# A change to a kernel

A Trainium2 kernel in Tile. Each change is traced through the code before it is run; then its result is given, and at the end why.

## The inputs

The reference program's inputs, by name, type and shape:

~~~text
x: float32 [32, 256, 320]
ctx_2048: float32 [32, 77, 512]
L0_xattn_to_q_w: float32 [320, 320]
L0_xattn_to_k_w: float32 [512, 320]
L0_xattn_to_v_w: float32 [512, 320]
L0_xattn_to_k_object_w: float32 [512, 320]
L0_xattn_to_v_object_w: float32 [512, 320]
L0_xattn_to_k_others_w: float32 [512, 320]
L0_xattn_to_v_others_w: float32 [512, 320]
L0_xattn_to_k_ip_w: float32 [512, 320]
L0_xattn_to_v_ip_w: float32 [512, 320]
L0_xattn_to_out_w: float32 [320, 320]
L0_xattn_to_out_b: float32 [320]
L1_xattn_Wq: float32 [320, 320]
L1_xattn_Wk: float32 [320, 512]
L1_xattn_Wv: float32 [320, 512]
L1_xattn_Wk_ip: float32 [320, 512]
L1_xattn_Wv_ip: float32 [320, 512]
L1_xattn_Wo: float32 [320, 320]
L1_xattn_bo: float32 [320]
~~~

## The kernel

This version passes the check below.

~~~python
from contextlib import ExitStack
import numpy as np
import concourse.bacc as bacc
import concourse.bass as bass
import concourse.tile as tile
from concourse import mybir
from concourse._compat import with_exitstack
from concourse.bass_utils import run_bass_kernel_spmd
from concourse.masks import make_identity
F32 = mybir.dt.float32
AF = mybir.ActivationFunctionType
ALU = mybir.AluOpType
AX = mybir.AxisListType
B, S, C, CA, L = 32, 256, 320, 512, 77
HEADS, HD = 20, 16
P = 128
NB = 2
NT = NB * S
NX = 2 * NT + S
NP = B // NB
NG = 5
NKA = CA // P
SCALE = 1.0 / HD**0.5
AHEAD = 4
def units_in_order():
    order = [(p, 0) for p in range(AHEAD)]
    for p in range(NP):
        order.append((p, 1))
        if p + AHEAD < NP:
            order.append((p + AHEAD, 0))
    return order
@with_exitstack
def xattn_kernel(ctx: ExitStack, tc: tile.TileContext, xT, cT, weights, biases, outT):
    nc = tc.nc
    const = ctx.enter_context(tc.tile_pool(name="const", bufs=1))
    io = ctx.enter_context(tc.tile_pool(name="io", bufs=3))
    work = ctx.enter_context(tc.tile_pool(name="work", bufs=3))
    probs = ctx.enter_context(tc.tile_pool(name="probs", bufs=4))
    ps_s = ctx.enter_context(tc.tile_pool(name="ps_s", bufs=3, space=bass.MemoryType.PSUM))
    ps_x = ctx.enter_context(tc.tile_pool(name="ps_x", bufs=2, space=bass.MemoryType.PSUM))
    units = units_in_order()
    NU = len(units)
    xs, cs = {}, {}
    def load_x(p):
        x_sb = io.tile([P, NX], F32, tag="x", name=f"x_{p}", bufs=AHEAD + 4)
        nc.sync.dma_start(out=x_sb, in_=xT[p])
        xs[p] = x_sb
    def load_context(u):
        p = units[u][0]
        c_sb = cs[u] = io.tile([P, NKA, NB * L], F32, tag="c", name=f"c_{u}", bufs=3)
        nc.sync.dma_start(out=c_sb, in_=cT[:, p])
    w_sb = []
    def load_weights(layer):
        wq, wk, wv, wo = weights[layer]
        d = {}
        for name, src in (("k", wk), ("q", wq), ("v", wv), ("o", wo)):
            if name in "kv":
                d[name] = const.tile([P, NKA, C], F32, name=f"w{name}_{layer}")
                nc.sync.dma_start(out=d[name], in_=src.rearrange("(t p) n -> p t n", p=P))
                continue
            d[name] = const.tile([P, 2, C], F32, name=f"w{name}_{layer}")
            nc.sync.dma_start(out=d[name], in_=src[0 : 2 * P].rearrange("(t p) n -> p t n", p=P))
            part = d[name + "2"] = const.tile([P, NB, 2 * P], F32, name=f"w{name}2_{layer}")
            both = d[name + "22"] = const.tile([P, P], F32, name=f"w{name}22_{layer}")
            nc.gpsimd.memset(part, 0.0)
            nc.gpsimd.memset(both, 0.0)
            for b in range(NB):
                r = slice(64 * b, 64 * b + 64)
                nc.sync.dma_start(out=part[r, b, :], in_=src[2 * P : C, 0 : 2 * P])
                nc.sync.dma_start(out=both[r, r], in_=src[2 * P : C, 2 * P : C])
        bias = d["b"] = const.tile([P, 3], F32, name=f"b_{layer}")
        src = biases[layer]
        nc.sync.dma_start(
            out=bias[:, 0:2], in_=src[0 : 2 * P].rearrange("(t p) n -> p (t n)", p=P)
        )
        for b in range(NB):
            nc.sync.dma_start(out=bias[64 * b : 64 * b + 64, 2:3], in_=src[2 * P : C])
        w_sb.append(d)
    load_context(0)
    load_weights(0)
    for p in range(AHEAD):
        load_x(p)
    load_weights(1)
    ident = const.tile([P, P], F32, name="ident")
    make_identity(nc, ident)
    vpads, maxes = [], []
    for i in range(3):
        v = const.tile([P, NB, HEADS // 2, 2, 2, HD], F32, name=f"vpad_{i}")
        nc.gpsimd.memset(v, 1.0)
        vpads.append(v)
    for i in range(2):
        m = const.tile([P, NB, 2, P], F32, name=f"max_{i}")
        nc.gpsimd.memset(m, 0.0)
        maxes.append(m)
    ctx.enter_context(tc.manual_schedule())
    r32 = const.tile([P, 32], F32, name="r32")
    nc.vector.tensor_reduce(r32, ident.rearrange("p (j c) -> p c j", c=32), AX.X, ALU.add)
    masks = const.tile([P, 2], F32, name="masks")
    nc.vector.tensor_reduce(masks, r32.rearrange("p (e d) -> p e d", d=HD), AX.X, ALU.add)
    less = const.tile([P, 2], F32, name="less")
    for e in range(2):
        i = HD * (1 - e)
        nc.vector.tensor_scalar_mul(less[:, e : e + 1], r32[:, i : i + 1], -1.0)
    st = [{} for _ in units]
    def cols(t):
        return slice(t * NT, (t + 1) * NT) if t < 2 else slice(2 * NT, NX)
    def of_group(x, g):
        if g < 4:
            return x[:, (g // 2) * NT + (g % 2) * S : (g // 2) * NT + (g % 2 + 1) * S]
        return x[:, 2 * NT : NX]
    def project(ps, w, w2, w22, x, t):
        if t < 2:
            m = slice(t * P, (t + 1) * P)
            nc.tensor.matmul(ps, w[:, 0, m], x[:, 0:NT], start=True, stop=False)
            for b in range(NB):
                nc.tensor.matmul(
                    ps[:, b * S : (b + 1) * S], w2[:, b, m], x[:, 2 * NT : NX], start=False, stop=False
                )
            nc.tensor.matmul(ps, w[:, 1, m], x[:, NT : 2 * NT], start=False, stop=True)
            return
        for kc in range(2):
            for b in range(NB):
                nc.tensor.matmul(
                    ps[64 * b : 64 * b + 64, 0:S],
                    w[:, kc, 2 * P : C],
                    x[:, kc * NT + b * S : kc * NT + (b + 1) * S],
                    start=(kc == 0),
                    stop=False,
                )
        nc.tensor.matmul(ps[:, 0:S], w22, x[:, 2 * NT : NX], start=False, stop=True)
    def keys(u):
        p, layer = units[u]
        w, c_sb = w_sb[layer], cs[u]
        kT = st[u]["k"] = work.tile([P, 2, NG, L], F32, tag="kT", name=f"kT_{u}", bufs=3)
        ps = ps_x.tile([P, 512], F32, tag="x", name=f"psk_{u}")
        for t in range(2):
            for kc in range(NKA):
                nc.tensor.matmul(
                    ps[:, t * 2 * L : (t + 1) * 2 * L],
                    w["k"][:, kc, t * P : (t + 1) * P],
                    c_sb[:, kc, :],
                    start=(kc == 0),
                    stop=(kc == NKA - 1),
                )
        for kc in range(NKA):
            for b in range(NB):
                nc.tensor.matmul(
                    ps[64 * b : 64 * b + 64, 4 * L : 5 * L],
                    w["k"][:, kc, 2 * P : C],
                    c_sb[:, kc, b * L : (b + 1) * L],
                    start=(kc == 0),
                    stop=(kc == NKA - 1),
                )
        src = ps[:, 0 : NG * L].rearrange("p (g k) -> p g k", k=L)
        for e in range(2):
            nc.vector.tensor_scalar_mul(kT[:, e], src, masks[:, e : e + 1])
        kM = st[u]["km"] = work.tile([P, 2, NG, L], F32, tag="kM", name=f"kM_{u}", bufs=3)
        for e in range(2):
            nc.gpsimd.tensor_scalar_add(kM[:, e], kT[:, e], less[:, e : e + 1])
    def queries(u, t):
        p, layer = units[u]
        w = w_sb[layer]
        if t == 0:
            st[u]["q"] = [
                work.tile([P, NX], F32, tag=f"q{e}", name=f"q{e}_{u}", bufs=3) for e in range(2)
            ]
        ps = ps_x.tile([P, 512], F32, tag="x", name=f"psq_{u}_{t}")
        project(ps, w["q"], w["q2"], w["q22"], xs[p], t)
        n = NT if t < 2 else S
        q0, q1 = st[u]["q"]
        nc.scalar.copy(q0[:, cols(t)], ps[:, 0:n])
        if t == 2:
            nc.sync.dma_start(out=q1, in_=q0)
    def vals(u, b):
        p, layer = units[u]
        w, c_sb = w_sb[layer], cs[u]
        vpad = st[u]["v"] = vpads[u % 3]
        ps = ps_x.tile([P, 512], F32, tag="x", name=f"psv_{u}_{b}")
        for kc in range(NKA):
            nc.tensor.matmul(
                ps[:L, :C],
                c_sb[:, kc, b * L : (b + 1) * L],
                w["v"][:, kc, :],
                start=(kc == 0),
                stop=(kc == NKA - 1),
            )
        nc.scalar.copy(
            vpad[:L, b].rearrange("p r e a d -> p r (e a) d")[:, :, 0:4:3, :],
            ps[:L, :C].rearrange("p (r e d) -> p r e d", e=2, d=HD),
        )
    def maxima(u, g):
        q0, kT, mx = st[u]["q"][0], st[u]["k"], maxes[u % 2]
        t, b = (g // 2, g % 2) if g < 4 else (2, 0)
        q = of_group(q0, g)
        ps = [ps_s.tile([P, 2, 512], F32, tag="s", name=f"psm_{u}_{g}_{h}") for h in range(2)]
        for c in range(S // P):
            for j in range(4):
                r = slice(32 * j, 32 * j + 32)
                nc.tensor.matmul(
                    ps[j // 2][:, j % 2, c * 2 * L : (c + 1) * 2 * L],
                    q[r, c * P : (c + 1) * P],
                    kT[r, :, g, :],
                    start=True,
                    stop=True,
                )
        for h in range(2):
            nc.vector.tensor_reduce(
                mx[:, b].rearrange("p c (j i) -> p j c i", i=32)[
                    :, 2 * h : 2 * h + 2, :, 2 * t : 2 * t + 2
                ],
                ps[h][:, :, : 4 * L].rearrange("p j (c e k) -> p j c e k", e=2, k=L),
                AX.X,
                ALU.max,
            )
    def turn(u):
        mx = maxes[u % 2]
        ps = ps_x.tile([P, 512], F32, tag="x", name=f"pst_{u}")
        for b in range(NB):
            for c in range(S // P):
                i = (2 * b + c) * P
                nc.tensor.transpose(ps[:, i : i + P], mx[:, b, c, :], ident)
        mT = work.tile([P, NB, S], F32, tag="mT", name=f"mT_{u}", bufs=2)
        nc.scalar.copy(mT.rearrange("p b n -> p (b n)"), ps)
        rows = mT.rearrange("(j i) b n -> i j b n", i=32)
        for e in range(2):
            q = st[u]["q"][e].rearrange("(j i) n -> i j n", i=32)[HD * (1 - e)]
            for t in range(2):
                nc.sync.dma_start(out=q[:, cols(t)], in_=rows[2 * t + e].rearrange("j b n -> j (b n)"))
            nc.sync.dma_start(out=q[:, cols(2)], in_=rows[4 + e, :, 0])
    def scores(u, g):
        kM = st[u]["km"]
        ps = [ps_s.tile([P, 2, 512], F32, tag="s", name=f"pss_{u}_{g}_{h}") for h in range(2)]
        for e in range(2):
            q = of_group(st[u]["q"][e], g)
            for j in range(4):
                r = slice(32 * j, 32 * j + 32)
                nc.tensor.matmul(
                    ps[j // 2][:L, j % 2, e * S : (e + 1) * S], kM[r, e, g, :], q[r, :],
                    start=True, stop=True,
                )
        for h in range(2):
            pT = probs.tile([P, 2, 512], F32, tag="pT", name=f"pT_{u}_{g}_{h}")
            nc.scalar.activation(pT[:L], ps[h][:L], AF.Exp, scale=SCALE)
            st[u]["p", g, h] = pT
    def values(u, g):
        vpad = st[u]["v"]
        if g == 0:
            st[u]["o"] = work.tile([P, NX], F32, tag="oT", name=f"oT_{u}", bufs=2)
        po = ps_x.tile([P, 2, S], F32, tag="x", name=f"po_{u}_{g}")
        pTs = [st[u].pop(("p", g, h)) for h in range(2)]
        for e in range(2):
            for j in range(4):
                if g < 4:
                    b, pair = g % 2, 4 * (g // 2) + j
                else:
                    b, pair = j // 2, 8 + j % 2
                nc.tensor.matmul(
                    po[32 * j : 32 * j + 32, e, :],
                    vpad[:L, b, pair, e].rearrange("p a d -> p (a d)"),
                    pTs[j // 2][:L, j % 2, e * S : (e + 1) * S],
                    start=True,
                    stop=True,
                )
        turned = work.tile([P, 2 * (S + HD)], F32, tag="turned", name=f"turned_{u}_{g}", bufs=2)
        nc.vector.transpose(turned[:, 0 : 2 * S], po.rearrange("p e n -> p (e n)"))
        sums = turned[:, HD : 2 * S - HD].rearrange("p (e n) -> p e n", e=2)[:, :, 0 : S - HD : 32]
        inv = work.tile([P, 2, S // 32], F32, tag="inv", name=f"inv_{u}_{g}", bufs=2)
        nc.vector.reciprocal(inv, sums)
        outs = turned.rearrange("p (e n) -> p e n", e=2)[:, :, 0:S]
        outs = outs.rearrange("p e (q r) -> p e q r", r=32)[:, :, :, 0:HD]
        normal = work.tile([P, S // 32, 2, HD], F32, tag="normal", name=f"normal_{u}_{g}", bufs=2)
        nc.vector.tensor_tensor(
            normal.rearrange("p q e d -> p e q d"),
            outs,
            inv.unsqueeze(3).broadcast_to([P, 2, S // 32, HD]),
            ALU.mult,
        )
        nc.vector.transpose(of_group(st[u]["o"], g), normal.rearrange("p q e d -> p (q e d)"))
    def finish(u, t):
        p, layer = units[u]
        w, x_sb, oT = w_sb[layer], xs[p], st[u]["o"]
        ps = ps_x.tile([P, 512], F32, tag="x", name=f"psy_{u}_{t}")
        project(ps, w["o"], w["o2"], w["o22"], oT, t)
        n = NT if t < 2 else S
        nc.vector.scalar_tensor_tensor(
            x_sb[:, cols(t)], ps[:, 0:n], w["b"][:, t : t + 1], x_sb[:, cols(t)], ALU.add, ALU.add
        )
        if t < 2:
            return
        if layer == 1:
            nc.sync.dma_start(out=outT[p], in_=x_sb)
        st[u].clear()
    place = {}
    def at(slot, where, step):
        place.setdefault((slot, where), []).append(step)
    for u, (p, layer) in enumerate(units):
        s = NG * u
        if layer == 0 and p >= AHEAD:
            at(s - 17, "load", lambda p=p: load_x(p))
        if u > 0:
            at(s - 14, "load", lambda u=u: load_context(u))
        at(s - 10, "late", lambda u=u: keys(u))
        for t in range(3):
            at(s - 9 + t, "early", lambda u=u, t=t: queries(u, t))
        for b in range(NB):
            at(s - 6 + b, "early", lambda u=u, b=b: vals(u, b))
        for g in range(NG):
            at(s - 7 + g, "maxima", lambda u=u, g=g: maxima(u, g))
            at(s + g, "scores", lambda u=u, g=g: scores(u, g))
            at(s + g + 1, "values", lambda u=u, g=g: values(u, g))
        at(s - 2, "late", lambda u=u: turn(u))
        for t in range(3):
            at(s + NG + 1 + t, "late", lambda u=u, t=t: finish(u, t))
    order = ("load", "scores", "early", "maxima", "values", "late")
    for slot in range(min(s for s, _ in place), max(s for s, _ in place) + 1):
        for where in order:
            for step in place.get((slot, where), ()):
                step()
def to_columns(x):
    a = x.reshape(NP, NB, S, C).transpose(0, 3, 1, 2)
    main = a[:, : 2 * P].reshape(NP, 2, P, NT).transpose(0, 2, 1, 3).reshape(NP, P, 2 * NT)
    rest = a[:, 2 * P :].transpose(0, 2, 1, 3).reshape(NP, P, S)
    return np.concatenate([main, rest], axis=2)
def from_columns(y):
    main = y[:, :, : 2 * NT].reshape(NP, P, 2, NT).transpose(0, 2, 1, 3).reshape(NP, 2 * P, NB, S)
    rest = y[:, :, 2 * NT :].reshape(NP, NB, C - 2 * P, S).transpose(0, 2, 1, 3)
    a = np.concatenate([main, rest], axis=1)
    return np.ascontiguousarray(a.transpose(0, 2, 3, 1)).reshape(B, S, C)
def kernel(
    x,
    ctx_2048,
    L0_xattn_to_q_w,
    L0_xattn_to_k_w,
    L0_xattn_to_v_w,
    L0_xattn_to_k_object_w,
    L0_xattn_to_v_object_w,
    L0_xattn_to_k_others_w,
    L0_xattn_to_v_others_w,
    L0_xattn_to_k_ip_w,
    L0_xattn_to_v_ip_w,
    L0_xattn_to_out_w,
    L0_xattn_to_out_b,
    L1_xattn_Wq,
    L1_xattn_Wk,
    L1_xattn_Wv,
    L1_xattn_Wk_ip,
    L1_xattn_Wv_ip,
    L1_xattn_Wo,
    L1_xattn_bo,
):
    x, ctx = np.asarray(x), np.asarray(ctx_2048)
    arrays = {
        "xT": to_columns(x),
        "cT": ctx.reshape(NP, NB * L, NKA, P).transpose(3, 0, 2, 1),
        "wq0": np.asarray(L0_xattn_to_q_w),
        "wk0": np.asarray(L0_xattn_to_k_w),
        "wv0": np.asarray(L0_xattn_to_v_w),
        "wo0": np.asarray(L0_xattn_to_out_w),
        "b0": np.asarray(L0_xattn_to_out_b).reshape(C, 1),
        "wq1": np.asarray(L1_xattn_Wq).T,
        "wk1": np.asarray(L1_xattn_Wk).T,
        "wv1": np.asarray(L1_xattn_Wv).T,
        "wo1": np.asarray(L1_xattn_Wo).T,
        "b1": np.asarray(L1_xattn_bo).reshape(C, 1),
    }
    arrays = {f"in_{k}_dram": np.ascontiguousarray(v) for k, v in arrays.items()}
    nc = bacc.Bacc("TRN2", target_bir_lowering=False, num_devices=1)
    t = {
        k[3:-5]: nc.dram_tensor(k, v.shape, mybir.dt.from_np(v.dtype), kind="ExternalInput").ap()
        for k, v in arrays.items()
    }
    outT = nc.dram_tensor("out_0_dram", (NP, P, NX), F32, kind="ExternalOutput").ap()
    with tile.TileContext(nc) as tc:
        xattn_kernel(
            tc,
            t["xT"],
            t["cT"],
            [[t[f"w{n}{i}"] for n in "qkvo"] for i in range(2)],
            [t["b0"], t["b1"]],
            outT,
        )
    r = run_bass_kernel_spmd(nc, [arrays], core_ids=[0])
    return from_columns(r.results[0]["out_0_dram"])
~~~

## The check

Each version is built for the chip and then run in the instruction-level simulator with its race detector on. The run must end, and the outputs must be finite and agree with the reference within bounds. A version can fail by a data race, a semaphore race, a deadlock, NaN or inf, wrong values, a read of memory that it has not written, or a refusal by the build. The simulator fills memory that was never written with NaN and refuses most reads of bytes that still belong to an earlier tile. Tile gives a tile its slot at its first write; tiles of one tag take their slots in the order in which the code first writes them, while other ready work may be reordered; a deadlock over slots is found when the kernel is built. The race detector takes semaphore waits and drains, with what follows from them, as order. Queue order serves between TensorE's matmuls and transposes, except in the row-tile case below; on another engine it does not order a compute instruction's write after an earlier compute instruction's read, whatever the distance. It also counts as data races, when nothing orders them, two engines on one PSUM bank and 32-partition quadrant, reads included; two matmuls from different row tiles of one tiling mode into one bank and quadrant; and two Pool instructions in which different Q7 cores both read or both write the same 16 partitions, the cores being counted from each operand's start partition. A wait on an engine's compute instruction covers its earlier compute instructions. Most reads of SBUF or PSUM bytes last written under another tensor's name are refused, padding included.

## Change 1, to the kernel above

~~~diff
--- before.py
+++ after.py
@@ -35,11 +35,12 @@
     const = ctx.enter_context(tc.tile_pool(name="const", bufs=1))
     io = ctx.enter_context(tc.tile_pool(name="io", bufs=3))
     work = ctx.enter_context(tc.tile_pool(name="work", bufs=3))
-    probs = ctx.enter_context(tc.tile_pool(name="probs", bufs=4))
-    ps_s = ctx.enter_context(tc.tile_pool(name="ps_s", bufs=3, space=bass.MemoryType.PSUM))
-    ps_x = ctx.enter_context(tc.tile_pool(name="ps_x", bufs=2, space=bass.MemoryType.PSUM))
+    probs = ctx.enter_context(tc.tile_pool(name="probs", bufs=8))
+    psum = ctx.enter_context(tc.tile_pool(name="psum", bufs=8, space=bass.MemoryType.PSUM))
     units = units_in_order()
     NU = len(units)
+    def bank(name):
+        return psum.tile([P, 512], F32, tag="bank", name=name)
     xs, cs = {}, {}
     def load_x(p):
         x_sb = io.tile([P, NX], F32, tag="x", name=f"x_{p}", bufs=AHEAD + 4)
@@ -60,13 +61,12 @@
                 continue
             d[name] = const.tile([P, 2, C], F32, name=f"w{name}_{layer}")
             nc.sync.dma_start(out=d[name], in_=src[0 : 2 * P].rearrange("(t p) n -> p t n", p=P))
-            part = d[name + "2"] = const.tile([P, NB, 2 * P], F32, name=f"w{name}2_{layer}")
+            part = d[name + "2"] = const.tile([P, 2 * P], F32, name=f"w{name}2_{layer}")
             both = d[name + "22"] = const.tile([P, P], F32, name=f"w{name}22_{layer}")
-            nc.gpsimd.memset(part, 0.0)
             nc.gpsimd.memset(both, 0.0)
             for b in range(NB):
                 r = slice(64 * b, 64 * b + 64)
-                nc.sync.dma_start(out=part[r, b, :], in_=src[2 * P : C, 0 : 2 * P])
+                nc.sync.dma_start(out=part[r, :], in_=src[2 * P : C, 0 : 2 * P])
                 nc.sync.dma_start(out=both[r, r], in_=src[2 * P : C, 2 * P : C])
         bias = d["b"] = const.tile([P, 3], F32, name=f"b_{layer}")
         src = biases[layer]
@@ -102,22 +102,27 @@
         i = HD * (1 - e)
         nc.vector.tensor_scalar_mul(less[:, e : e + 1], r32[:, i : i + 1], -1.0)
     st = [{} for _ in units]
-    def cols(t):
-        return slice(t * NT, (t + 1) * NT) if t < 2 else slice(2 * NT, NX)
     def of_group(x, g):
         if g < 4:
             return x[:, (g // 2) * NT + (g % 2) * S : (g // 2) * NT + (g % 2 + 1) * S]
         return x[:, 2 * NT : NX]
-    def project(ps, w, w2, w22, x, t):
-        if t < 2:
-            m = slice(t * P, (t + 1) * P)
-            nc.tensor.matmul(ps, w[:, 0, m], x[:, 0:NT], start=True, stop=False)
+    def project(ps, w, w2, x):
+        for t in range(2):
             for b in range(NB):
-                nc.tensor.matmul(
-                    ps[:, b * S : (b + 1) * S], w2[:, b, m], x[:, 2 * NT : NX], start=False, stop=False
-                )
-            nc.tensor.matmul(ps, w[:, 1, m], x[:, NT : 2 * NT], start=False, stop=True)
-            return
+                r = slice(64 * b, 64 * b + 64)
+                nc.tensor.matmul(
+                    ps[t][b][:, 0:S], w2[r, t * P : (t + 1) * P], x[r, 2 * NT : NX],
+                    start=True, stop=False,
+                )
+        for t in range(2):
+            for kc in range(2):
+                for b in range(NB):
+                    i = kc * NT + b * S
+                    nc.tensor.matmul(
+                        ps[t][b][:, 0:S], w[:, kc, t * P : (t + 1) * P], x[:, i : i + S],
+                        start=False, stop=(kc == 1),
+                    )
+    def project_rest(ps, w, w22, x):
         for kc in range(2):
             for b in range(NB):
                 nc.tensor.matmul(
@@ -132,7 +137,7 @@
         p, layer = units[u]
         w, c_sb = w_sb[layer], cs[u]
         kT = st[u]["k"] = work.tile([P, 2, NG, L], F32, tag="kT", name=f"kT_{u}", bufs=3)
-        ps = ps_x.tile([P, 512], F32, tag="x", name=f"psk_{u}")
+        ps = bank(f"psk_{u}")
         for t in range(2):
             for kc in range(NKA):
                 nc.tensor.matmul(
@@ -157,25 +162,29 @@
         kM = st[u]["km"] = work.tile([P, 2, NG, L], F32, tag="kM", name=f"kM_{u}", bufs=3)
         for e in range(2):
             nc.gpsimd.tensor_scalar_add(kM[:, e], kT[:, e], less[:, e : e + 1])
-    def queries(u, t):
+    def queries(u):
         p, layer = units[u]
         w = w_sb[layer]
-        if t == 0:
-            st[u]["q"] = [
-                work.tile([P, NX], F32, tag=f"q{e}", name=f"q{e}_{u}", bufs=3) for e in range(2)
-            ]
-        ps = ps_x.tile([P, 512], F32, tag="x", name=f"psq_{u}_{t}")
-        project(ps, w["q"], w["q2"], w["q22"], xs[p], t)
-        n = NT if t < 2 else S
+        q0, _ = st[u]["q"] = [
+            work.tile([P, NX], F32, tag=f"q{e}", name=f"q{e}_{u}", bufs=3) for e in range(2)
+        ]
+        ps = [[bank(f"psq_{u}_{t}_{b}") for b in range(NB)] for t in range(2)]
+        project(ps, w["q"], w["q2"], xs[p])
+        for g in range(4):
+            nc.scalar.copy(of_group(q0, g), ps[g // 2][g % 2][:, 0:S])
+    def queries_rest(u):
+        p, layer = units[u]
+        w = w_sb[layer]
         q0, q1 = st[u]["q"]
-        nc.scalar.copy(q0[:, cols(t)], ps[:, 0:n])
-        if t == 2:
-            nc.sync.dma_start(out=q1, in_=q0)
+        ps = bank(f"psq_{u}_2")
+        project_rest(ps, w["q"], w["q22"], xs[p])
+        nc.scalar.copy(of_group(q0, 4), ps[:, 0:S])
+        nc.sync.dma_start(out=q1, in_=q0)
     def vals(u, b):
         p, layer = units[u]
         w, c_sb = w_sb[layer], cs[u]
         vpad = st[u]["v"] = vpads[u % 3]
-        ps = ps_x.tile([P, 512], F32, tag="x", name=f"psv_{u}_{b}")
+        ps = bank(f"psv_{u}_{b}")
         for kc in range(NKA):
             nc.tensor.matmul(
                 ps[:L, :C],
@@ -192,29 +201,28 @@
         q0, kT, mx = st[u]["q"][0], st[u]["k"], maxes[u % 2]
         t, b = (g // 2, g % 2) if g < 4 else (2, 0)
         q = of_group(q0, g)
-        ps = [ps_s.tile([P, 2, 512], F32, tag="s", name=f"psm_{u}_{g}_{h}") for h in range(2)]
+        ps = [bank(f"psm_{u}_{g}_{j}") for j in range(4)]
         for c in range(S // P):
             for j in range(4):
                 r = slice(32 * j, 32 * j + 32)
                 nc.tensor.matmul(
-                    ps[j // 2][:, j % 2, c * 2 * L : (c + 1) * 2 * L],
+                    ps[j][:, c * 2 * L : (c + 1) * 2 * L],
                     q[r, c * P : (c + 1) * P],
                     kT[r, :, g, :],
                     start=True,
                     stop=True,
                 )
-        for h in range(2):
+        for j in range(4):
+            i = 32 * j + 2 * t
             nc.vector.tensor_reduce(
-                mx[:, b].rearrange("p c (j i) -> p j c i", i=32)[
-                    :, 2 * h : 2 * h + 2, :, 2 * t : 2 * t + 2
-                ],
-                ps[h][:, :, : 4 * L].rearrange("p j (c e k) -> p j c e k", e=2, k=L),
+                mx[:, b, :, i : i + 2],
+                ps[j][:, : 4 * L].rearrange("p (c e k) -> p c e k", e=2, k=L),
                 AX.X,
                 ALU.max,
             )
     def turn(u):
         mx = maxes[u % 2]
-        ps = ps_x.tile([P, 512], F32, tag="x", name=f"pst_{u}")
+        ps = bank(f"pst_{u}")
         for b in range(NB):
             for c in range(S // P):
                 i = (2 * b + c) * P
@@ -225,29 +233,28 @@
         for e in range(2):
             q = st[u]["q"][e].rearrange("(j i) n -> i j n", i=32)[HD * (1 - e)]
             for t in range(2):
-                nc.sync.dma_start(out=q[:, cols(t)], in_=rows[2 * t + e].rearrange("j b n -> j (b n)"))
-            nc.sync.dma_start(out=q[:, cols(2)], in_=rows[4 + e, :, 0])
+                nc.sync.dma_start(out=q[:, t * NT : (t + 1) * NT], in_=rows[2 * t + e].rearrange("j b n -> j (b n)"))
+            nc.sync.dma_start(out=q[:, 2 * NT : NX], in_=rows[4 + e, :, 0])
     def scores(u, g):
         kM = st[u]["km"]
-        ps = [ps_s.tile([P, 2, 512], F32, tag="s", name=f"pss_{u}_{g}_{h}") for h in range(2)]
+        ps = [bank(f"pss_{u}_{g}_{j}") for j in range(4)]
         for e in range(2):
             q = of_group(st[u]["q"][e], g)
             for j in range(4):
                 r = slice(32 * j, 32 * j + 32)
                 nc.tensor.matmul(
-                    ps[j // 2][:L, j % 2, e * S : (e + 1) * S], kM[r, e, g, :], q[r, :],
+                    ps[j][:L, e * S : (e + 1) * S], kM[r, e, g, :], q[r, :],
                     start=True, stop=True,
                 )
-        for h in range(2):
-            pT = probs.tile([P, 2, 512], F32, tag="pT", name=f"pT_{u}_{g}_{h}")
-            nc.scalar.activation(pT[:L], ps[h][:L], AF.Exp, scale=SCALE)
-            st[u]["p", g, h] = pT
+        st[u]["p", g] = [probs.tile([P, 512], F32, tag="pT", name=f"pT_{u}_{g}_{j}") for j in range(4)]
+        for j in range(4):
+            nc.scalar.activation(st[u]["p", g][j][:L], ps[j][:L], AF.Exp, scale=SCALE)
     def values(u, g):
         vpad = st[u]["v"]
         if g == 0:
             st[u]["o"] = work.tile([P, NX], F32, tag="oT", name=f"oT_{u}", bufs=2)
-        po = ps_x.tile([P, 2, S], F32, tag="x", name=f"po_{u}_{g}")
-        pTs = [st[u].pop(("p", g, h)) for h in range(2)]
+        po = bank(f"po_{u}_{g}")
+        pT = st[u].pop(("p", g))
         for e in range(2):
             for j in range(4):
                 if g < 4:
@@ -255,14 +262,14 @@
                 else:
                     b, pair = j // 2, 8 + j % 2
                 nc.tensor.matmul(
-                    po[32 * j : 32 * j + 32, e, :],
+                    po[32 * j : 32 * j + 32, e * S : (e + 1) * S],
                     vpad[:L, b, pair, e].rearrange("p a d -> p (a d)"),
-                    pTs[j // 2][:L, j % 2, e * S : (e + 1) * S],
+                    pT[j][:L, e * S : (e + 1) * S],
                     start=True,
                     stop=True,
                 )
         turned = work.tile([P, 2 * (S + HD)], F32, tag="turned", name=f"turned_{u}_{g}", bufs=2)
-        nc.vector.transpose(turned[:, 0 : 2 * S], po.rearrange("p e n -> p (e n)"))
+        nc.vector.transpose(turned[:, 0 : 2 * S], po)
         sums = turned[:, HD : 2 * S - HD].rearrange("p (e n) -> p e n", e=2)[:, :, 0 : S - HD : 32]
         inv = work.tile([P, 2, S // 32], F32, tag="inv", name=f"inv_{u}_{g}", bufs=2)
         nc.vector.reciprocal(inv, sums)
@@ -276,42 +283,51 @@
             ALU.mult,
         )
         nc.vector.transpose(of_group(st[u]["o"], g), normal.rearrange("p q e d -> p (q e d)"))
-    def finish(u, t):
-        p, layer = units[u]
-        w, x_sb, oT = w_sb[layer], xs[p], st[u]["o"]
-        ps = ps_x.tile([P, 512], F32, tag="x", name=f"psy_{u}_{t}")
-        project(ps, w["o"], w["o2"], w["o22"], oT, t)
-        n = NT if t < 2 else S
+    def add(u, g, ps):
+        p, layer = units[u]
+        x = of_group(xs[p], g)
+        t = g // 2
         nc.vector.scalar_tensor_tensor(
-            x_sb[:, cols(t)], ps[:, 0:n], w["b"][:, t : t + 1], x_sb[:, cols(t)], ALU.add, ALU.add
-        )
-        if t < 2:
-            return
+            x, ps[:, 0:S], w_sb[layer]["b"][:, t : t + 1], x, ALU.add, ALU.add
+        )
+    def finish(u):
+        w = w_sb[units[u][1]]
+        ps = [[bank(f"psy_{u}_{t}_{b}") for b in range(NB)] for t in range(2)]
+        project(ps, w["o"], w["o2"], st[u]["o"])
+        for g in range(4):
+            add(u, g, ps[g // 2][g % 2])
+    def finish_rest(u):
+        p, layer = units[u]
+        w = w_sb[layer]
+        ps = bank(f"psy_{u}_2")
+        project_rest(ps, w["o"], w["o22"], st[u]["o"])
+        add(u, 4, ps)
         if layer == 1:
-            nc.sync.dma_start(out=outT[p], in_=x_sb)
+            nc.sync.dma_start(out=outT[p], in_=xs[p])
         st[u].clear()
     place = {}
     def at(slot, where, step):
         place.setdefault((slot, where), []).append(step)
     for u, (p, layer) in enumerate(units):
         s = NG * u
+        last = u == NU - 1
         if layer == 0 and p >= AHEAD:
-            at(s - 17, "load", lambda p=p: load_x(p))
+            at(s - 14, "load", lambda p=p: load_x(p))
         if u > 0:
-            at(s - 14, "load", lambda u=u: load_context(u))
-        at(s - 10, "late", lambda u=u: keys(u))
-        for t in range(3):
-            at(s - 9 + t, "early", lambda u=u, t=t: queries(u, t))
-        for b in range(NB):
-            at(s - 6 + b, "early", lambda u=u, b=b: vals(u, b))
+            at(s - 12, "load", lambda u=u: load_context(u))
+        at(s - 8, "full", lambda u=u: queries(u))
+        at(s - 7, "full", lambda u=u: keys(u))
+        at(s - 6, "full", lambda u=u: vals(u, 0))
+        at(s - 5, "full", lambda u=u: vals(u, 1))
+        at(s - 5, "full", lambda u=u: queries_rest(u))
         for g in range(NG):
-            at(s - 7 + g, "maxima", lambda u=u, g=g: maxima(u, g))
+            at(s - 6 + g, "maxima", lambda u=u, g=g: maxima(u, g))
             at(s + g, "scores", lambda u=u, g=g: scores(u, g))
             at(s + g + 1, "values", lambda u=u, g=g: values(u, g))
-        at(s - 2, "late", lambda u=u: turn(u))
-        for t in range(3):
-            at(s + NG + 1 + t, "late", lambda u=u, t=t: finish(u, t))
-    order = ("load", "scores", "early", "maxima", "values", "late")
+        at(s - 2, "full", lambda u=u: turn(u))
+        at(s + NG + 1, "full", lambda u=u: finish(u))
+        at(s + NG + (1 if last else 4), "full", lambda u=u: finish_rest(u))
+    order = ("load", "maxima", "scores", "values", "full")
     for slot in range(min(s for s, _ in place), max(s for s, _ in place) + 1):
         for where in order:
             for step in place.get((slot, where), ()):
~~~

### Trace

1. The hunks in order.
- Pools: `probs` goes to 8 bufs. `ps_s` and `ps_x` become one pool `psum`, tag "bank", 8 slots of [128,512] fp32.
- `load_weights`: `part` shrinks to [P,256], loses its memset, and is filled by two DMAs `part[r, :]`.
- `project`: now four banks `ps[t][b]`, opened by K=64 matmuls on rows `r`. `project_rest` holds the old t=2 branch; `cols` is removed.
- `keys`, `vals`, `turn`: PSUM tile from `bank`.
- `queries` splits into `queries` (groups 0-3) and `queries_rest` (group 4 and the DMA `q1 <- q0`).
- `maxima`, `scores`: four single banks, four reduces or activations, four `pT` tiles.
- `turn`: `cols(t)` written out as the same slices.
- `values`: `po` is a flat bank.
- `finish` splits into `add`, `finish`, `finish_rest`.
- Schedule: new slots, and the order `("load", "maxima", "scores", "values", "full")`.

2. Space. One tag of 8 × 2 KiB fills the 8 banks exactly. `pT` was 4 × 4 KiB and is now 8 × 2 KiB, the same 16 KiB. `part` halves. Nothing grows.

3. Does `part` keep unwritten bytes without the memset? `part[r, :]` for b = 0, 1 writes rows 0-63 and 64-127 over all 256 columns, so the tile is fully written before `w2[r, ...]` reads it. The Pool memset and its waits leave with no reader depending on them.

4. `project`. `ps[t][b][:, 0:S]` starts with `w2[r, t*P:(t+1)*P]` against `x[r, 2*NT:NX]`. `to_columns` puts batch b's channels 256-319 on rows 64b to 64b+63, and both operands start at partition 64b. The two row tiles write different banks, `ps[t][0]` and `ps[t][1]`. The later full-array matmuls are of another tiling mode, use `start=False`, and add `x[:, kc*NT + b*S : +S]`, which is batch b of channel block kc. Each bank has a single `start=True`. The copy target `of_group(q0, g)` is at column (g//2)·NT + (g%2)·S, which matches `ps[g//2][g%2]`. The projection is right.

5. `maxima` and `scores` layout. Each row tile j has its own bank `ps[j]`. The old output index was (j·32 + 2t, +2) inside `mx[:, b, c]`, and the new one is `i = 32*j + 2*t`, the same. The reduce reads columns 0-307, all written by c = 0, 1. `scores` writes `[:L, 0:512]` and the activation reads `[:L]`. `po[32j:32j+32, e*S:(e+1)*S]` covers the whole bank. All of these close.

6. Emission order of unit u, with s = 5u. Within one slot, "maxima" is traced before "full".
- s-8 full: `queries`.
- s-7 full: `keys`.
- s-6 maxima: g=0; full: `vals(u,0)`.
- s-5 maxima: g=1; full: `vals(u,1)`, then `queries_rest`.
- s-4, s-3, s-2 maxima: g = 2, 3, 4.
- s-2 full: `turn`.

`maxima(u,0)` needs `kT` (s-7) and group 0 of `q0` (s-8), both traced earlier. `maxima(u,4)` reads group 4, written at s-5. `turn` follows `maxima(u,4)` in the same slot because "full" comes last. The `q1` copy at s-5 follows all five group writes and precedes `turn`'s row overwrites at s-2. For u=0 the slots run -8 to -2 in the same order.

7. Does layer 1 read `x` before layer 0 has added to it? The units are (0,0),(1,0),(2,0),(3,0),(0,1),(4,0),(1,1),(5,0),(2,1),(6,0),(3,1),(7,0),(4,1),… with (p,1) at 4+2p for p ≤ 11, (p+4,0) at 5+2p, and (12..15,1) at 28..31.
- p=0: layer 0 at u=0. `finish` is at slot 6 and `finish_rest` at slot 9; `queries(4)` is at 12.
- p=4: u=5 and u=12, seven units apart.
- p=15: layer 0 at u=27 (s=135), `finish_rest` at 144; `queries(31)` at 155-8 = 147.

The smallest gap is 4 units, which gives s+9 < s+12. `project` in `queries` reads the group 4 columns as well, and these are updated at s+9, in time. This suspicion closes with three slots to spare.

8. `finish` and `finish_rest` against `values`. `values(u,4)` is at s+5 and `finish` at s+6, so all of `oT` is written. Both read `oT`, not `x`, so the split adds do not feed each other. `add` uses bias column g//2, which gives 0,0,1,1,2 as before. For the last unit both steps sit at s+6 in append order, `finish` then `finish_rest`, and the output DMA follows every add. `st[u].clear()` at s+9 comes after the last use of `st[u]`.

9. Slots of `oT` (bufs 2). `oT_u` is first written at s+1 and last read at s+9 (full). `oT_{u+2}` is first written at s+11. Two are live at most, so no wait points forward.

10. Slots of `q0`, `q1`, `kT`, `kM` (bufs 3). `q0_u` lives from s-8 to s+4, and `q0_{u+3}` is written at s+7. `q1_u` lives from s-5 to s+4. `kM_u` lives from s-7 to s+4, and the reuse is at s+8. `kT_u` is last read at s-2. Each release is traced before the write that needs it.

11. Slots of `c` (bufs 3). Loaded at s-12, last read by `vals(u,1)` at s-5; `c_{u+3}` loads at s+3. `vpads[u % 3]` is written at s-6 and s-5 and read up to s+5; unit u+3 writes it at s+9. `maxes[u % 2]` is written from s-6 and read at s-2; unit u+2 writes it from s+4. All are free in time.

12. Slots of `x` (bufs 8). `x_p` for p ≥ 4 loads at 5(2p-3)-14 = 10p-29. `x_8` loads at 51 and needs `x_0`, released by the store at u=4, slot 29. `x_15` loads at 121; `x_7` is stored at u=18, slot 99. The margin is 22 slots.

13. Slots of `pT` (8). `scores(g)` writes four tiles at s+g; `values(g)` reads them at s+g+1, after `scores(g+1)` in that slot. Eight are live, exactly the pool. `scores(g+2)` at s+g+2 takes the tiles that `values(g)` released a slot earlier. The old code had the same relation at 4 tiles of double size. This holds across units, since `scores(u+1,0)` at s+5 precedes `values(u,4)`, with `values(u,3)` traced at s+4.

14. Can the 8 banks deadlock? Every bank is written and read inside one step, at most four per step. A bank wait therefore points at a reader from an earlier step, or at one whose own needs (steps 9-13) lie earlier. In slot s+6, for example, maxima takes 4, scores 4, values 1 after the maxima reduces, then `finish` 4 and `keys` 1. No cycle forms.

15. Bank conflicts and stale bytes. Each bank has one reading engine: ScalarE for `queries`, `scores`, `vals`, `turn`; VectorE for `maxima`, `add`, `keys`, `values`. Reads stay in written columns, `[:, 0:S]` for the projections. In `project_rest` the kc=0 matmuls carry `start=True` on different quadrants. The Trainium skill, "PSUM — Partial Sum Buffer", states that such a start clears bits only for the quadrants written, so the halves do not disturb each other. A reused bank starts only after its release, which depends on all earlier accessors, TensorE writes included.

16. Weighing. No fault was found. The riskiest new access is the pair of K=64 row-tile matmuls in `project`, closed by `ps = [[bank(...) for b in range(NB)] for t in range(2)]`, which gives each row tile its own bank. Next is the exactly full `pT` pool, closed by `values` releasing four tiles before the following `scores`. The version is forecast to pass.

Verdict before the run: it passes the check (chance of passing: 80 in 100).

### Result

The version passed the check. It also gave the right result on a Trainium2 chip.

## Why change 1 passed

A near version failed with a data race:

~~~text
PsumBankConflict: PSUM bank conflict (core 0): PE WRITE(psq_0_0_158) and the earlier PE WRITE(psq_0_0_158) both use PSUM bank 0, partitions 0-31, and nothing orders them: the earlier instruction is PE instruction #1 and engine PE is only synchronized with PE instructions through #0. PSUM collision: two Tensor Engine matmuls from different row tiles (stationary operands at SBUF partitions 0 and 64, tiling mode 64x128) write the same PSUM bank quadrant (partitions 0-127 and 0-127) without ordering. The PE array runs different row tiles of one tiling mode concurrently; on trn2 this is NRT error 1004 (PSUM_COLLISION) at 4 or more fp32 columns per matmul and silently wrong sums at 1-2 columns.
[cut]
~~~

From that version to this one (the hunks that bear on the fault; 4 others are left out):

~~~diff
--- before.py
+++ after.py
@@ -110,20 +108,19 @@
         return x[:, 2 * NT : NX]
     def project(ps, w, w2, x):
-        for b0, start in ((0, True), (1, False)):
-            for t in range(2):
-                b = (b0 + t) % 2
-                nc.tensor.matmul(
-                    ps[t][:, b * S : (b + 1) * S],
-                    w2[64 * b : 64 * b + 64, t * P : (t + 1) * P],
-                    x[64 * b : 64 * b + 64, 2 * NT : NX],
-                    start=start,
-                    stop=False,
+        for t in range(2):
+            for b in range(NB):
+                r = slice(64 * b, 64 * b + 64)
+                nc.tensor.matmul(
+                    ps[t][b][:, 0:S], w2[r, t * P : (t + 1) * P], x[r, 2 * NT : NX],
+                    start=True, stop=False,
                 )
         for t in range(2):
             for kc in range(2):
-                nc.tensor.matmul(
-                    ps[t], w[:, kc, t * P : (t + 1) * P], x[:, kc * NT : (kc + 1) * NT],
-                    start=False, stop=(kc == 1),
-                )
+                for b in range(NB):
+                    i = kc * NT + b * S
+                    nc.tensor.matmul(
+                        ps[t][b][:, 0:S], w[:, kc, t * P : (t + 1) * P], x[:, i : i + S],
+                        start=False, stop=(kc == 1),
+                    )
     def project_rest(ps, w, w22, x):
         for kc in range(2):
@@ -172,8 +169,8 @@
             work.tile([P, NX], F32, tag=f"q{e}", name=f"q{e}_{u}", bufs=3) for e in range(2)
         ]
-        ps = [bank(f"psq_{u}_{t}") for t in range(2)]
+        ps = [[bank(f"psq_{u}_{t}_{b}") for b in range(NB)] for t in range(2)]
         project(ps, w["q"], w["q2"], xs[p])
-        for t in range(2):
-            nc.scalar.copy(q0[:, cols(t)], ps[t])
+        for g in range(4):
+            nc.scalar.copy(of_group(q0, g), ps[g // 2][g % 2][:, 0:S])
     def queries_rest(u):
         p, layer = units[u]
@@ -305,5 +302,5 @@
         ps = bank(f"psy_{u}_2")
         project_rest(ps, w["o"], w["o22"], st[u]["o"])
-        add(u, 2, ps)
+        add(u, 4, ps)
         if layer == 1:
             nc.sync.dma_start(out=outT[p], in_=xs[p])
~~~

The easiest place to break is the pair of K=64 matmuls that open each accumulation in `project`. Their operands `w2[r, ...]` and `x[r, 2 * NT : NX]` start at partition 0 for b = 0 and at partition 64 for b = 1. They are two row tiles of one tiling mode, and both write all 128 output partitions. The deciding rule is in the message, and the Trainium skill, "PSUM — Partial Sum Buffer", agrees: different row tiles of one tiling mode must not write one bank and quadrant without ordering, and queue order does not provide it.

The near version used `ps = [bank(f"psq_{u}_{t}") for t in range(2)]` and wrote `ps[t][:, b * S : (b + 1) * S]`. For t = 0 the loop gives b = 0, then b = 1, so both row tiles wrote `psq_0_0`. That is the pair in the message, "stationary operands at SBUF partitions 0 and 64, tiling mode 64x128". Disjoint columns and a matmul to another bank in between gave no order.

This version allocates `[[bank(f"psq_{u}_{t}_{b}") for b in range(NB)] for t in range(2)]` and writes `ps[t][b][:, 0:S]`, so each bank sees one 64-row tile; `finish` does likewise. The original kernel needed no such split: `part` was zero-padded and `w2[:, b, m]` spanned all 128 rows.

The trace in hindsight. Steps 4 and 16 decided it: they named the row-tile matmuls in `project` and the per-batch banks that separate them.

Step 14 is false in its example: "In slot s+6 ... then `finish` 4 and `keys` 1". `keys` is placed at s - 7, so relative to unit u it falls in slots s+3 and s+8. Slot s+6 holds `finish(u)` with 4 banks and no other "full" step (only the last unit adds its `finish_rest` there), since s'-8, s'-7, s'-6, s'-5, s'-2 and s'+9 give s+2, s+3, s+4, s+5, s+3 and s+4 modulo 5. Slot s+6 also holds `maxima` 4, `scores` 4 and `values` 1.

The pass settles the exactly full `pT` pool (step 13) and the bank slots (step 14): no deadlock was found.

To carry over. When a change replaces a zero-padded full-height matmul by matmuls on partition slices of the operands, list for each PSUM bank the start partitions of the stationary operands that write it. Two row tiles of one tiling mode need separate banks when they write the same quadrant and nothing orders them, even at disjoint columns.
